# A change to a kernel

A Trainium2 kernel in raw Bass. Each change is traced through the code before it is run; then its result is given, and at the end why.

## The inputs

From the reference program:

~~~python
kernel_name = 'mk_gnn_preln_d4_gnn_r32_9aa2c1'
~~~

The reference program's inputs, by name, type and shape:

~~~text
x: float32 [3125, 256]
src: int32 [50000]
dst: int32 [50000]
edge_attr_5: float32 [50000, 5]
edge_weight: float32 [50000]
L0_gnn_edge_rep: float32 [6250, 256]
L0_gnn_W1: float32 [512, 256]
L0_gnn_g1: float32 [256]
L0_gnn_b1: float32 [256]
L0_gnn_W2a: float32 [256, 512]
L0_gnn_g2a: float32 [512]
L0_gnn_b2a: float32 [512]
L0_gnn_W2b: float32 [512, 256]
L0_gnn_g2b: float32 [256]
L0_gnn_b2b: float32 [256]
L0_gnn_epsilon: float32 []
L1_gnn_lin0_w: float32 [256, 256]
L1_gnn_lin0_b: float32 [256]
L1_gnn_conv_w: float32 [3, 256, 256]
L2_gnn_weight: float32 [256, 256]
L2_gnn_attn_l: float32 [4, 64]
L2_gnn_attn_r: float32 [4, 64]
L3_gnn_W1: float32 [256, 256]
L3_gnn_b1: float32 [256]
L3_gnn_W2: float32 [256, 256]
L3_gnn_b2: float32 [256]
L3_gnn_wa1: float32 [256]
L3_gnn_ba1: float32 [1]
L3_gnn_wa2: float32 [256]
L3_gnn_ba2: float32 [1]
~~~

## The kernel

This version passes the check below. Parts that the changes do not touch are left out, as marked.

~~~python
from contextlib import ExitStack
import concourse.bass as bass
from concourse import mybir
ALU = mybir.AluOpType
ACT = mybir.ActivationFunctionType
F32 = mybir.dt.float32
F32R = mybir.dt.float32r
BF16 = mybir.dt.bfloat16
F16 = mybir.dt.float16
U8 = mybir.dt.uint8
I32 = mybir.dt.int32
AX_X = mybir.AxisListType.X
P = 128
N = 3125
E = 50000
H = 256
NT = -(-N // P)
NP = NT * P
LAST = N - (NT - 1) * P
BLK = 448
NB = -(-N // BLK)
LD = NB * BLK
JH = H // P
NG = 7
NCH = 392
GRP = NCH // NG
NE = -(-E // P)
ROWS_E = E // P
LAST_E = E - ROWS_E * P
NBAT = NCH // 8
KS = 416
NPASS = KS // 8
KQ = KS // 2
PAT = 17152
assert GRP * NG == NCH and NBAT * 8 == NCH and NPASS * 8 == KS and (NCH * P + NT * (P - 1)) // P <= KS
BN_EPS = 1e-5
SPARE = NP * LD
TINY = 1e-20
HEADS = 4
OC = H // HEADS
# ... lines 41 to 44 left out
RING = 6
# ... lines 46 to 53 left out
LG = 5
# ... lines 55 to 59 left out
FRONT_BANKS = (0, 4, 5, 6, 7)
SORT_G = EARLY + -(-NBAT // 3)
LEFT = (GRP - SORT_G) * NG
# ... lines 63 to 74 stand in the diff
assert MID_W == PAIR_0 * 2 * NG and GRP % 2 == 0
class Signal:
    def __init__(self, sem):
        self.sem, self.n, self.extra = sem, 0, 0
    def on(self, ins, by=1):
        ins.then_inc(self.sem, by)
        self.n += by
        return self.n + self.extra
def wait(eng, sem, value):
    if isinstance(value, int) and value <= 0:
        return
    eng.wait_ge(sem, value)
# ... lines 87 to 130 left out
def gnn_kernel(nc, x, src, dst, edge_weight, edge_rep, W1, g1, b1, W2a, g2a, b2a, W2b, g2b, b2b,
# ... lines 132 to 145 left out
    with ExitStack() as ctx:
        def sb(name, shape, dt=F32):
            return ctx.enter_context(nc.sbuf_tensor(name, shape, dt))
        def sem(name):
            return ctx.enter_context(nc.semaphore(name))
# ... lines 151 to 157 stand in the diff
        tab_x = nc.dram_tensor("tab_x", (NP, XE), F32).ap()
        tab_l = nc.dram_tensor("tab_l", (NP, HEADS), F32).ap()
        counts_rows = counts[0:SPARE].rearrange("(r c) o -> r (c o)", c=LD)
        weights_rows = weights[0:SPARE].rearrange("(r c) o -> r (c o)", c=LD)
        W_ = NT * H
        reg_at = -(-nc.sbuf_base // 32) * 32
        reg = sb("reg", [P, 6 * W_])
        def rounded(name, at, n):
            return nc.alloc_sbuf_tensor_at(name, [P, n], F32R, offset=reg_at + 4 * at)
        def typed(name, at, n, dt):
            return nc.alloc_sbuf_tensor_at(name, [P, n], dt, offset=at)
        def view(at, *dims):
            n = 1
            for d in dims:
                n *= d
            v = reg[:, at:at + n]
            if len(dims) == 1:
                return v
            if len(dims) == 2:
                return v.rearrange("p (a b) -> p a b", a=dims[0])
            return v.rearrange("p (a b c) -> p a b c", a=dims[0], b=dims[1])
        RA, RB, RC, RD, RE, RF = (k * W_ for k in range(6))
        x_nat = view(RA, NT, H)
        g_nat = view(RB, NT, H)
# ... lines 182 to 186 left out
        zeros = ring_t[:, 0:BLK]
# ... lines 188 to 209 left out
        en, en_odd = view(RD, NT, H), view(RB, NT, H)
        F0 = RE
        unit_at = F0
        unit_hot = [typed(f"unit_hot{k}", reg_at + 4 * unit_at + 2 * k * 8 * P, 8 * P, BF16) for k in range(2)]
        at = F0 + 8 * P
        hot_s = [typed(f"hot_s{k}", reg_at + 4 * at + 2 * k * BLK, KS, BF16) for k in range(8)]; at += 4 * BLK
        hot_l = [typed(f"hot_l{k}", reg_at + 4 * at + 4 * k * P, 2 * P, BF16) for k in range(8)]; at += 8 * P
        lane, slot = view(at, NCH), view(at + NCH, NCH); at += 2 * NCH
        int_a, int_b = view(at, NCH).bitcast(I32), view(at + NCH, NCH).bitcast(I32); at += 2 * NCH
        mean_row = view(at, H); at += H
# ... lines 220 to 243 stand in the diff
        rows_at = (tuple(RF + DR + k * UW for k in range(ROWS)),) * 4 + (
            (RF + LD, RF + LD + UW, RD + ROWS * UW, RD + (ROWS + 1) * UW),)
        assert DR + ROWS * UW <= W_ and LD + 2 * UW <= W_ and (ROWS + 2) * UW <= W_
        supT, x0T, dinv_row = view(RD, JH, NP), view(RE, JH, NP), view(RF, DR)
        gT2 = view(RF, JH, NP)
# ... lines 249 to 275 left out
        t_hi, t_nlo, t_w, t_cell, t_c, t_wc, vals_c, pay1 = [table(k) for k in range(8)]
        dist = [dist0, pay1[:, 0:P]]
        cw4 = typed("cw4", wts_at + 4 * 8 * NCH, 4 * NCH, BF16)[:, :].rearrange("p (c f) -> p c f", f=4)
        assert 10 * NCH <= CONV
        ix_w = wts[:, CONV:CONV + NCH].bitcast(I32)
        vals_w = wts[:, CONV + NCH:CONV + 2 * NCH]
        ix_c = wts[:, CONV + 2 * NCH:CONV + 3 * NCH].bitcast(I32)
# ... lines 283 to 288 stand in the diff
        after_p = sb("after_p", [P, P])
        steps = sb("steps", [P, KS], F16)
        absg, nb_row = sb("absg", [P, H]), sb("nb_row", [P, H])
        tile_ix = sb("tile_ix", [P, KS], I32)
        consts = sb("consts", [P, 16])
        my_row, spare, k_col, t_col, neg_a = (
            consts[:, 0:1], consts[:, 1:1 + NG], consts[:, 8:12], consts[:, 12:16], sb("neg_a", [P, JH]))
# ... lines 296 to 304 left out
        sc = sb("sc", [P, 4, NT])
        dinv = sb("dinv", [P, NT])
# ... lines 307 to 309 left out
        el = sb("el", [P, NT, HEADS])
        al = sb("al", [P, NT, HEADS])
        am = sb("am", [P, 2, NT])
        cnt = am[:, 1, :]
# ... lines 314 to 322 stand in the diff
        memset_done, consts_ready, raw_ready, x_loaded, er_loaded, w_loaded, w1_loaded = names(
            "memset_done", "consts_ready", "raw_ready", "x_loaded", "er_loaded", "w_loaded", "w1_loaded")
        g_loaded, w1_signed, zeroed_c, zeroed_w, conv_loaded = names(
            "g_loaded", "w1_signed", "zeroed_c", "zeroed_w", "conv_loaded")
# ... lines 327 to 329 left out
        centred, tables_stored, cells_ready_cp, cells_stored, raw_cvt = names(
            "centred", "tables_stored", "cells_ready_cp", "cells_stored", "raw_cvt")
        totals_ready, scanned, tables_ready = names("totals_ready", "scanned", "tables_ready")
        hot_ready, sorted_n, low_ready, dist_ready, hw_ready, deg_done = names(
# ... lines 334 to 336 left out
        pair_loaded = [sem(f"pair_loaded{k}") for k in range(2)]
        pair_tested, pair_tot, pair_ready = names("pair_tested", "pair_tot", "pair_ready")
        r_loaded = [sem(f"r_loaded{k}") for k in range(2)]
        count_added, weight_added, pool_go = names("count_added", "weight_added", "pool_go")
        tile_col, tile_row, tile_ready = names("tile_col", "tile_row", "tile_ready")
        s_low_ready, s_ix_ready, low_T, low_copied, low_stored = names(
# ... lines 343 to 352 stand in the diff
        ring_used, att_sig, att_mul = sem("ring_used"), sem("att_sig"), sem("att_mul")
        rows_high, rows_low = sem("rows_high"), sem("rows_low")
        lhs_in, lhs_high, lhs_low = sem("lhs_in"), sem("lhs_high"), sem("lhs_low")
        bnn_var, bnn_std, bnn_scale, bnn_relu = sem("bnn_var"), sem("bnn_std"), sem("bnn_scale"), sem("bnn_relu")
        sup_tail = sem("sup_tail")
        gat_w_ready, xt_stored, gi_ready, gat_loaded, l_stored, x_plus = names(
            "gat_w_ready", "xt_stored", "gi_ready", "gat_loaded", "l_stored", "x_plus")
        edge_l = [sem(f"edge_l{s}") for s in range(NSPLIT)]
        edge_x = [sem(f"edge_x{s}") for s in range(NSPLIT)]
        gi_cleared = sem("gi_cleared")
        exp_in, exp_out = sem("exp_in"), sem("exp_out")
        late_rows, xi_ready, xj_ready, out_t, stored = names("late_rows", "xi_ready", "xj_ready", "out_t", "stored")
        tail0, x_added = sem("tail0"), sem("x_added")
        def nat(d, rows=NP):
            return d[0:(NT - 1) * P].rearrange("(t p) c -> p t c", p=P)
# ... lines 368 to 373 left out
        def bcast(v, n):
            return v.unsqueeze(2).to_broadcast([v.shape[0], v.shape[1], n])
        def empty_bank(eng, g, also=()):
            eng.wait_ge(filled, g + 1)
# ... lines 378 to 383 stand in the diff
        def unit(q):
            return q // PU, q % PU // GU, q % GU // 2, q % 2
# ... lines 386 to 395 left out
        def lhs_split(pi, part):
            return lhs_r[lhs_at[pi][part]][:, :].rearrange("p (t c) -> p t c", c=H)
# ... lines 398 to 403 left out
        def high_rows(q):
# ... lines 405 to 415 left out
            else:
                nc.scalar.activation(high, ring[q % RING][:, 0:w], ACT.Identity,
                                     scale=dinv[:, t:t + 1]).then_inc(rows_high, 1)
        def low_rows(q):
            pi, _, t, _ = unit(q)
            w = unit_width(q)
            rows, high, low = ring[q % RING][:, 0:w], rows_split(pi, q)[:, 0:w].bitcast(F32), low_part(q)[:, 0:w]
# ... lines 423 to 426 left out
            else:
                nc.vector.scalar_tensor_tensor(low, rows, dinv[:, t:t + 1], high, ALU.mult,
                                               ALU.subtract).then_inc(rows_low, 1)
# ... lines 430 to 438 left out
        def _(sp):
            sp.wait_ge(memset_done, 1)
            full = 3 * P * P
            for raw, dram in ((raw_dst, dst), (raw_src, src), (raw_w, edge_weight)):
                sp.dma_start(raw[:, 0:3, :], dram[0:full].rearrange("(b p e) -> p b e", p=P, e=P)).then_inc(raw_ready, 16)
                sp.dma_start(raw[0:ROWS_E - 3 * P, 3, :], dram[full:ROWS_E * P].rearrange("(p e) -> p e", e=P)).then_inc(raw_ready, 16)
# ... lines 445 to 455 stand in the diff
                    sp.dma_start(rows[t * P:(t + 1) * P].rearrange("r (a b) -> r a b", a=NB), wide).then_inc(zeroed, 16)
                sp.dma_start(flat[SPARE:SPARE + n * P].rearrange("(a p) o -> p (a o)", p=P), zeros[:, 0:n]).then_inc(zeroed, 16)
            sp.wait_ge(low_copied, 1)
            sp.dma_start(low_rows_d[0:3 * P].rearrange("(b p) e -> p b e", p=P),
                         low_sb[:, 0:3 * P].rearrange("p (b e) -> p b e", e=P)).then_inc(low_stored, 16)
            sp.dma_start(low_rows_d[3 * P:KS], low_sb[4 * P - KS:P, 3 * P:4 * P]).then_inc(low_stored, 16)
            sp.wait_ge(low_stored, 32)
            def load_cells(g):
                sp.wait_ge(same_ready, cells_free(g))
                k, _ = cells_slot(g)
                sp.dma_start(cells_b[k], cells[g * NG:(g + 1) * NG].rearrange("a e -> (a e)").unsqueeze(0).to_broadcast([P, NG * P])).then_inc(r_loaded[k], 16)
            def load_low(i):
                if i >= 2:
                    sp.wait_ge(oT_ready, i - 1)
                sp.dma_start(dr[i % 2][:, :], low_rows_d[8 * i:8 * i + 8].rearrange("a e -> (a e)").unsqueeze(0).to_broadcast([P, 8 * P])).then_inc(dr_loaded[i % 2], 16)
            def store_z(s):
# ... lines 472 to 478 stand in the diff
                if i + 2 < NPASS:
                    load_low(i + 2)
                store_z(2 * i)
                store_z(2 * i + 1)
                for q in range(4 * i, 4 * i + 4):
                    if TESTED.get(q, GRP) + 2 < GRP:
# ... lines 485 to 491 stand in the diff
                sp.dma_start(cells_b[i % 2], cells[g * NG:(g + 1) * NG].rearrange("a e -> (a e)").unsqueeze(0).to_broadcast([P, NG * P])).then_inc(pair_loaded[i % 2], 16)
            sp.wait_ge(same_ready, NG * GRP)
# ... lines 494 to 501 stand in the diff
            def load_unit(q):
                pi, gi, t, h = unit(q)
# ... lines 504 to 509 left out
            def stream(pi):
                if pi == 1:
                    sp.wait_ge(weight_added, 16 * NE)
# ... lines 513 to 560 left out
        def _(pool):
# ... lines 562 to 575 left out
            def add_count(k):
                if k % NG == 0:
                    pool.wait_ge(cells_ready, k // NG + 1)
                    wait(pool, count_added, 16 * k)
# ... lines 580 to 582 left out
            def add_weight(k):
                if k < MID_W and k % NG == 0:
                    pool.wait_ge(cells_ready, k // NG + 1)
                    wait(pool, weight_added, 16 * k)
# ... lines 587 to 590 left out
                    pool.sem_inc(pool_go, 1)
                pool.indirect_dma_start(weights, bass.IndirectOffsetOnAxis(ap=ix_w[:, k:k + 1], axis=0),
# ... lines 593 to 599 stand in the diff
            done_c = done_w = 0
            def add_counts(n):
                nonlocal done_c
                for k in range(done_c, min(NE, done_c + n)):
                    add_count(k)
                done_c = min(NE, done_c + n)
            def add_weights(n):
# ... lines 607 to 609 left out
                done_w = min(NE, done_w + n)
            pool.wait_ge(zeroed_c, 16 * (NT + 1))
            add_counts(W_FROM)
            pool.wait_ge(zeroed_w, 16 * (NT + 1))
            while done_c < C_FIRST:
# ... lines 615 to 626 stand in the diff
                add_counts(NG)
                add_weights(W_MID[k % len(W_MID)])
            assert done_w == MID_W
            add_weights(NE)
            pool.memset(i_src[:, :], N).then_inc(gi_cleared, 1)
            pool.memset(i_dst[:, :], N).then_inc(gi_cleared, 1)
            pool.wait_ge(gi_cleared, 2)
            full = (NT - 1) * P
            for ix, dram in ((i_src, src), (i_dst, dst)):
                pool.dma_start(ix[:, 0:NT - 1], dram[0:full].rearrange("(t p) -> p t", p=P)).then_inc(gi_ready, 16)
                pool.dma_start(ix[0:LAST, NT - 1:NT], dram[full:N].unsqueeze(1)).then_inc(gi_ready, 16)
            pool.wait_ge(gi_ready, 64)
            pool.wait_ge(l_stored, 16)
            for s in range(NSPLIT):
                for t in range(s * LG, (s + 1) * LG):
                    pool.indirect_dma_start(el[:, t, :], None, tab_l,
                                            bass.IndirectOffsetOnAxis(ap=i_src[:, t:t + 1], axis=0)).then_inc(edge_l[s], 16)
# ... lines 644 to 651 left out
        def _(act):
# ... lines 653 to 655 left out
            def layernorm(k, before=lambda q: None, stage=None, dest=None):
                def apply(q):
                    act.wait_ge(ln_scale, k * (NT // LG) + q + 1)
                    for t in range(q * LG, (q + 1) * LG):
                        act.activation(g_nat[:, t, :], x_nat[:, t, :], ACT.Relu, bias=sc[:, 3, t:t + 1],
                                       scale=sc[:, 2, t:t + 1]).then_inc(ln_out, 1)
# ... lines 662 to 707 left out
            def load_cells(g):
                wait(act, same_ready, cells_free(g))
                k, _ = cells_slot(g)
                act.dma_start(cells_b[k], cells[g * NG:(g + 1) * NG].rearrange("a e -> (a e)").unsqueeze(0).to_broadcast([P, NG * P])).then_inc(r_loaded[k], 16)
# ... lines 712 to 722 left out
            load_cells(2)
            copy_pairs("P", g_nat)
# ... lines 725 to 733 stand in the diff
                for c in range(8 * i, 8 * i + 8):
                    wait(act, sorted_n, c - 7)
                    h, u = hot_l[c % 8], unit_hot[i % 2][:, c % 8 * P:(c % 8 + 1) * P]
                    act.activation(h[:, 0:P], u, ACT.Copy, scale=pay1[:, c:c + 1])
                    act.activation(h[:, P:2 * P], u, ACT.Copy, scale=pay2[:, c:c + 1]).then_inc(lanes_ready, 1)
                if i % 3 == 0:
# ... lines 740 to 759 stand in the diff
            def high_lhs(pi, s, dest, got):
                act.wait_ge(lhs_in, lhs_step(pi, s))
                act.activation(dest, got, ACT.Copy).then_inc(lhs_high, 1)
            def high_step(pi, s):
                ts = slice(s * LG, (s + 1) * LG)
                got = en if pi == 0 else view(lhs_at[pi][1], NT, H)
# ... lines 766 to 773 left out
            for stage, dest, nj in (("h2", h2T, 2 * JH), ("h3", h3T, JH)):
                if stage == "h3":
                    act.wait_ge(filled, number["h2", (2 * JH - 1, NB - 1)] + 1)
                for j in range(nj):
# ... lines 778 to 784 left out
                    for b in range(NB):
                        act.activation(dest[:, j, b * BLK:(b + 1) * BLK], dest[:, j, b * BLK:(b + 1) * BLK], ACT.Relu,
                                       bias=sc[:, 3, j:j + 1], scale=sc[:, 2, j:j + 1]).then_inc(bnn_relu, 1)
# ... lines 788 to 791 left out
            for j in range(JH):
                for b in range(NB):
                    bank = empty_bank(act, number["x0", (j, b)])
                    emptied(act.activation(x0T[:, j, b * BLK:(b + 1) * BLK], bank[:, 0:BLK], ACT.Relu,
                                           bias=vec[:, V0["lin0_b"] + j:V0["lin0_b"] + j + 1]))
# ... lines 797 to 815 left out
            for j in range(JH):
                for b in range(NB):
                    bank = empty_bank(act, number["xi", (j, b)])
                    emptied(act.activation(xiT[:, j, b * BLK:(b + 1) * BLK], bank[:, 0:BLK], ACT.Identity,
                                           bias=vec[:, V0["ab1"] + j:V0["ab1"] + j + 1]))
            for b in range(NB):
                bank = empty_bank(act, number["a1", (b,)])
                emptied(act.activation(a1row[:, b * BLK:(b + 1) * BLK], bank[:, 0:BLK], ACT.Identity,
                                       bias=epsc[:, 1:2]))
# ... lines 825 to 841 left out
        def _(pe):
# ... lines 843 to 987 left out
            for b, o in enumerate((0, P, 2 * P, KS - P)):
                m = pe.transpose(ps[6][:, b * P:(b + 1) * P], s_low[:, o:o + P], ident[:, :])
            m.then_inc(low_T, 1)
            pe.wait_ge(tile_ready, 1)
            pe.wait_ge(low_copied, 1)
# ... lines 993 to 998 stand in the diff
                    pe.wait_ge(z_ready, q - 1)
                if q % 4 == 0:
# ... lines 1001 to 1010 stand in the diff
                pe.wait_ge(low_ready, c + 1)
                pe.matmul(deg_bank[:, 0:2 * NT], low[c % 4], hw[c // 8 % 2][:, c % 8, :], start=(c == 0), stop=(c == NCH - 1),
                          skip_group_check=True).then_inc(deg_done, 1)
# ... lines 1014 to 1037 stand in the diff
                for q in range(4 * i, 4 * i + 4):
                    wait(pe, en_added, 2 * (q - 3))
                    for k in (2 * q, 2 * q + 1):
# ... lines 1041 to 1046 stand in the diff
                for y in range(NG):
                    for k in range(NG):
                        o = (k * NG + y) * P
                        m = pe.matmul(pair_bank_w[i % 2][:, 4 * y:4 * y + 4], cross[i % 2][:, o:o + P],
                                      cw4[:, (2 * (PAIR_0 + i) + 1) * NG + k, :], start=(k == 0), stop=(k == NG - 1),
                                      skip_group_check=True)
# ... lines 1053 to 1102 left out
        def _(v):
            step = Signal(ctx.enter_context(nc.semaphore("dve_step")))
            loop_signals = [step]
            def do(ins):
                v.wait_ge(step.sem, step.on(ins))
# ... lines 1108 to 1141 left out
            def max_zero(t):
                return v.tensor_scalar(t, t, 0.0, None, ALU.max)
# ... lines 1144 to 1193 left out
            def group_cells(g):
                v.wait_ge(same_tot, g + 1)
                gs = slice(g * NG, (g + 1) * NG)
                got = tot_bank[:, 0:4 * NG].rearrange("p (k f) -> p k f", f=4)
# ... lines 1198 to 1208 left out
            for t in range(NT):
                wait(v, totals_ready, t - 1)
                v.tensor_scalar(masks[:, t % 2 * NCH:(t % 2 + 1) * NCH], t_hi, float(t), None, ALU.is_equal, ALU.add,
                                accum_out=tot[:, t:t + 1]).then_inc(totals_ready, 1)
            do(v.tensor_copy(cols_ps, cols[:, :]))
# ... lines 1214 to 1220 stand in the diff
            do(v.tensor_scalar(sign, sign, 2.0, -1.0, ALU.mult, ALU.add))
            do(v.tensor_tensor(absg[:, :], absg[:, :], sign, ALU.mult))
            v.wait_ge(w1_loaded, 16)
            v.tensor_tensor(w1[:, :, :], w1[:, :, :], sign.unsqueeze(1).to_broadcast([P, 2 * JH, H]), ALU.mult).then_inc(w1_signed, 1)
# ... lines 1225 to 1245 left out
            for t in range(NT):
# ... lines 1247 to 1251 left out
                last = v.copy_predicated(pos, mask_t, scan[t % 2])
# ... lines 1253 to 1261 left out
            def centre(k, nat_t):
                bank = empty_bank(v, number["mean", (k,)])
                v.tensor_scalar(mean_row, bank[:, 0:H], 1.0 / N, None, ALU.mult).then_inc(drained_v, 1)
                after(number["mean", (k,)])
                v.tensor_tensor(nat_t, nat_t, mean_row.unsqueeze(1).to_broadcast([P, NT, H]), ALU.subtract).then_inc(centred, 1)
                v.wait_ge(centred, k + 1)
            def one_hots(i):
                wait(v, lanes_ready, 8 * (i - 1))
                v.tensor_tensor(unit_hot[i % 2][:, :].rearrange("p (k e) -> p k e", k=8), cols_ps.unsqueeze(1).to_broadcast([P, 8, P]),
                                bcast(lane[:, 8 * i:8 * i + 8], P), ALU.is_equal).then_inc(unit_ready, 1)
                for c in range(8 * i, 8 * i + 8):
                    wait(v, sorted_n, c - 7)
# ... lines 1274 to 1279 stand in the diff
                wait(v, deg_done, 8 * (i - 1))
                cs, h = slice(8 * i, 8 * i + 8), hw[i % 2]
                do(v.tensor_tensor(h[:, :, NT:2 * NT], cols_ps[:, 0:NT].unsqueeze(1).to_broadcast([P, 8, NT]), bcast(t_hi[:, cs], NT),
                                   ALU.is_equal))
                v.tensor_tensor(h[:, :, 0:NT], h[:, :, NT:2 * NT], bcast(t_w[:, cs], NT), ALU.mult).then_inc(hw_ready, 1)
            for i in range(NBAT):
# ... lines 1286 to 1288 left out
                if i == 33:
                    v.wait_ge(q_high_ready, 1)
                    v.tensor_tensor(q_low[:, :], q_nat.rearrange("p t c -> p (t c)"), lhs_r[RB][:, :].bitcast(F32), ALU.subtract).then_inc(q_ready, 1)
# ... lines 1292 to 1297 left out
            v.wait_ge(sorted_n, NCH)
# ... lines 1299 to 1303 left out
            v.tensor_scalar(s_low, sort_bank[1][:, 0:KS], -1.0, None, ALU.add).then_inc(s_low_ready, 1)
            v.wait_ge(tile_row, 1)
            v.tensor_copy(tile_ix[0:1, :], ps[7][0:1, 0:KS]).then_inc(tile_ready, 1)
            v.wait_ge(low_T, 1)
            v.tensor_copy(low_sb[:, :], ps[6][:, :]).then_inc(low_copied, 1)
            v.wait_ge(zeroed_c, 16 * (NT + 1))
            v.wait_ge(zeroed_w, 16 * (NT + 1))
            def destination_T(i):
# ... lines 1312 to 1382 stand in the diff
                                ALU.is_equal).then_inc(hotd_ready, 1)
            def messages(i):
                v.wait_ge(z_loaded[i % 3], 16 * (i // 3 + 1))
# ... lines 1386 to 1396 stand in the diff
                    v.wait_ge(m_sum, q + 1)
                    wait(v, en_added, k - 1)
                    at_t = (en, en_odd)[k % 2][:, bass.ds(tiles[k % 8], 1), :]
# ... lines 1400 to 1405 stand in the diff
                for k in range(NG):
                    c = (2 * (PAIR_0 + i) + 1) * NG + k
# ... lines 1408 to 1410 left out
            def pair_cells(i):
# ... lines 1412 to 1414 left out
                got = pair_bank_w[i % 2][:, 0:4 * NG].rearrange("p (k f) -> p k f", f=4)
# ... lines 1416 to 1439 left out
            def edge_new(s):
                for t in range(s * LG, (s + 1) * LG):
                    last = v.scalar_tensor_tensor(en[:, t, :], nb_row[:, :], cnt[:, t:t + 1], en[:, t, :], ALU.mult, ALU.subtract)
# ... lines 1443 to 1464 left out
            for r, (stage, src_T, nj, gam, bet) in enumerate((("h2", h2T, 2 * JH, "g2a", "b2a"), ("h3", h3T, JH, "g2b", "b2b"))):
                for j in range(nj):
                    for b in range(NB):
                        v.wait_ge(drained_a, nth[number[stage, (j, b)]])
                        last = v.bn_stats(stats[:, j * NB + b, :], src_T[:, j, b * BLK:min(N, (b + 1) * BLK)])
# ... lines 1470 to 1637 left out
~~~

## The check

Each version is built for the chip and then run in the instruction-level simulator with its race detector on. The run must end, and the outputs must be finite and agree with the reference within bounds. A version can fail by a data race, a semaphore race, a deadlock, NaN or inf, wrong values, a read of memory that it has not written, or a refusal by the build. The simulator fills memory that was never written with NaN and refuses most reads of bytes that still belong to an earlier tile.

## Change 1, to the kernel above

~~~diff
--- before.py
+++ after.py
@@ -63,12 +63,14 @@
 TESTS = [range(q * LEFT // KQ, (q + 1) * LEFT // KQ) for q in range(KQ)]
 TESTED = {q: SORT_G + n // NG for q in range(KQ) for n in TESTS[q] if n % NG == NG - 1}
 assert len(TESTED) == GRP - SORT_G
-ZS, SQ = 8, 4
+ZS = 8
+ZW = 2 * H + 8
+P_PART = 7
 C_FIRST = 112
-C_PER = 1
-W_FROM, W_PER, W_MID = 42, 7, (7, 7, 4, 3, 7)
+C_EVERY = 8
+W_FROM, W_PER, W_MID = 42, 7, (4,) * 15 + (3,)
 FIRST_W = -(-max(0, C_FIRST - W_FROM) // NG) * W_PER
-LEFT_C = -(-(NE - -(-(C_FIRST + KS // 4 * C_PER) // NG) * NG) // NG)
+LEFT_C = -(-(NE - -(-(C_FIRST + KS // C_EVERY) // NG) * NG) // NG)
 MID_W = -(-FIRST_W // NG) * NG + sum(W_MID[k % len(W_MID)] for k in range(LEFT_C))
 PAIR_0 = -(-MID_W // (2 * NG))
 PAIRS = GRP // 2 - PAIR_0
@@ -151,7 +153,7 @@
         ctx.enter_context(nc.allow_non_contiguous_dma(reason="channel vectors onto partitions"))
         counts = nc.dram_tensor("counts", (SPARE + NG * P, 1), F32).ap()
         weights = nc.dram_tensor("weights", (SPARE + 2 * NG * P, 1), F32).ap()
-        tab_p = nc.dram_tensor("tab_p", (NP, H), F32).ap()
+        tab_p = nc.dram_tensor("tab_p", (NP, 2 * H), F32).ap()
         zbuf = nc.dram_tensor("zbuf", (P, KS, H), F32).ap()
         cells = nc.dram_tensor("cells", (NCH, P), F32).ap()
         low_rows_d = nc.dram_tensor("low_rows_d", (KS, P), BF16).ap()
@@ -220,24 +222,31 @@
         assert at <= F0 + W_
         tmp_s = [view(at + k * KS, KS) for k in range(2)]; at += 2 * KS
         low_sb = typed("low_sb", reg_at + 4 * at, 4 * P, BF16); at += 2 * P
-        assert at <= F0 + 11264
-        gp = view(F0, 8, H)
-        Z_AT = F0 + 8 * H
-        zz = [view(Z_AT + k * 2 * H, 2 * H) for k in range(ZS)]
-        zsq = [view(Z_AT + (ZS + k) * 2 * H, 2 * H) for k in range(SQ)]
-        assert (ZS + SQ) * 2 * H <= 24 * H
-        def z_both(q):
-            return view(Z_AT + q % ZS * 2 * H, 2, (ZS + q % SQ - q % ZS) * 2 * H)[:, :, 0:2 * H]
-        zsum = view(F0, 4 * H)
-        dr = [typed(f"dr{k}", reg_at + 4 * (F0 + 32 * H) + 2 * k * 8 * P, 8 * P, BF16) for k in range(2)]
-        oT = [rounded(f"oT{k}", F0 + 36 * H + k * 8 * P, 8 * P) for k in range(2)]
+        low_sb_end = at
+        at = F0 + 28 * H
+        p_high_r = [rounded(f"p_high_r{k}", at + k * P_PART * H, P_PART * H) for k in range(2)]
+        p_high = [t[:, :].bitcast(F32).rearrange("p (t c) -> p t c", c=H) for t in p_high_r]
+        assert low_sb_end <= at and at + 2 * P_PART * H <= 6 * W_ - NG * P
+        gp_r = rounded("gp_r", F0, 8 * 2 * H)
+        gp = gp_r[:, :].bitcast(F32).rearrange("p (k c) -> p k c", c=2 * H)
+        Z_AT = F0 + 16 * H
+        zz = [view(Z_AT + k * ZW, ZW) for k in range(ZS)]
+        def z_rows(q):
+            return view(Z_AT + q % ZS * ZW + 2, 2, H + 2)[:, :, 0:H]
+        at = Z_AT + ZS * ZW
+        dr = [typed(f"dr{k}", reg_at + 4 * at + 2 * k * 8 * P, 8 * P, BF16) for k in range(2)]
+        at += 8 * P
+        oT = [rounded(f"oT{k}", at + k * 8 * P, 8 * P) for k in range(2)]
+        at += 2 * 8 * P
+        ident_r = rounded("ident_r", at, P)
+        assert at + P <= 6 * W_ - NG * P and at >= F0 + 28 * H + 2 * P_PART * H
         at = F0 + 44 * H
         low = [view(at + k * P, P) for k in range(4)]
         dist0 = view(at + 4 * P, P)
         assert at + 5 * P <= 6 * W_ - NG * P
         zin = [view(F0 + 8 * H + k * 8 * H, 8, H) for k in range(3)]
         hot_d = [view(F0 + k * 8 * P, 8, P) for k in range(2)]
-        var_t, mean_t = view(F0, H), view(F0 + H, H)
+        diag_t = view(F0, JH, P)
         uT, h2T, h3T = view(RD, JH, NP), view(RE, 2 * JH, NP), view(RD, JH, NP)
         lhs_at = ((RB, RE), (RB, RC), (RB, RC), (RB, RC), (RB, RE))
         DR = (NB - 1) * BLK
@@ -283,6 +292,8 @@
         s_ix = w1_flat[:, 0:KS].bitcast(I32)
         s_low = w1_flat[:, KS:2 * KS]
         ident = sb("ident", [P, P])
+        bn_c = sb("bn_c", [P, 8, JH])
+        g_col, b_col = sb("g_col", [P, JH]), sb("b_col", [P, JH])
         ones = sb("ones", [P, P])
         cols = sb("cols", [P, P])
         prior = sb("prior", [P, P])
@@ -314,9 +325,9 @@
         banks = ctx.enter_context(nc.psum_tensor("banks", [P, 8 * 512], F32))
         ps = [banks[:, k * 512:(k + 1) * 512] for k in range(8)]
         pair_bank_w = (ps[1], ps[6])
-        deg_bank, tot_bank, stat_bank, sort_bank = ps[0], ps[1], ps[4], (ps[4], ps[5])
+        deg_bank, tot_bank, stat_bank, sort_bank = ps[0], ps[1], (ps[6], ps[7]), (ps[4], ps[5])
         mask, cols_ps = banks[:, 2 * 512:2 * 512 + NG * P], banks[:, 2 * 512 + NG * P:4 * 512]
-        nb_ps, zacc = ps[2][:, 0:H], banks[:, 6 * 512:8 * 512]
+        nb_ps = ps[2][:, 0:H]
         assert NG * P + P == 2 * 512
         def names(*given):
             return [sem(n) for n in given]
@@ -343,10 +354,11 @@
             "s_low_ready", "s_ix_ready", "low_T", "low_copied", "low_stored")
         gathered = [sem(f"gathered{k}") for k in range(8)]
         dr_loaded = [sem(f"dr_loaded{k}") for k in range(2)]
-        oT_ready, zq_done, z_ready, sq_ready, z_acc = names("oT_ready", "zq_done", "z_ready", "sq_ready", "z_acc")
+        oT_ready, zq_done, z_ready, z_acc, pads_ready = names("oT_ready", "zq_done", "z_ready", "z_acc", "pads_ready")
+        p_high_ready, p_low_ready, p_stored = names("p_high_ready", "p_low_ready", "p_stored")
         z_stored = [sem(f"z_stored{k}") for k in range(ZS // 2)]
-        stat_done, bn_var, bn_std, edge_bn, deg_var, deg_std, abs_a, a_cols, gT_scaled = names(
-            "stat_done", "bn_var", "bn_std", "edge_bn", "deg_var", "deg_std", "abs_a", "a_cols", "gT_scaled")
+        bn_var, bn_std, deg_var, deg_std, nb_ready, nb_rows, gT_scaled = names(
+            "bn_var", "bn_std", "deg_var", "deg_std", "nb_ready", "nb_rows", "gT_scaled")
         z_loaded = [sem(f"z_loaded{k}") for k in range(3)]
         hotd_ready, msg_ready, m_sum, en_added = names("hotd_ready", "msg_ready", "m_sum", "en_added")
         ring_full = [sem(f"ring_full{k}") for k in range(RING)]
@@ -378,6 +390,8 @@
             return ps[bank_of[g]]
         def tiles_of(key, per):
             return range(key[-1] * per, min(NT, key[-1] * per + per))
+        p_parts = [range(a, min(NT, a + P_PART)) for a in range(0, NT, P_PART)]
+        TABLE_STORES = 1 + len(p_parts) + 2 + 3
         passes = ["agg0", "agg10", "agg11", "agg12", "agg3"]
         GU = 2 * NT
         PU = len(GROUPS) * GU
@@ -445,11 +459,13 @@
                 sp.dma_start(raw[ROWS_E - 3 * P:ROWS_E - 3 * P + 1, 3, 0:LAST_E],
                              dram[ROWS_E * P:E].unsqueeze(0)).then_inc(raw_ready, 16)
             sp.dma_start(absg[:, :], g1.unsqueeze(0).to_broadcast([P, H])).then_inc(g_loaded, 16)
-            sp.dma_start(nb_row[:, :], b1.unsqueeze(0).to_broadcast([P, H])).then_inc(g_loaded, 16)
+            sp.dma_start(g_col[:, :], g1.rearrange("(j p) -> p j", p=P)).then_inc(g_loaded, 16)
+            sp.dma_start(b_col[:, :], b1.rearrange("(j p) -> p j", p=P)).then_inc(g_loaded, 16)
             sp.dma_start(epsc[:, 0:1], epsilon.unsqueeze(0).to_broadcast([P, 1])).then_inc(g_loaded, 16)
             sp.dma_start(w1[:, :, :], W1.rearrange("(j p) n -> p j n", p=P)).then_inc(w1_loaded, 16)
             sp.wait_ge(memset_done, 2)
-            sp.dma_start(tab_p[N:NP], zeros[0:NP - N, 0:H]).then_inc(tables_stored, 16)
+            sp.dma_start(tab_p[N:NP].rearrange("r (a b) -> r a b", a=2),
+                         zeros[0:NP - N, 0:H].unsqueeze(1).to_broadcast([NP - N, 2, H])).then_inc(tables_stored, 16)
             wide = zeros.unsqueeze(1).to_broadcast([P, NB, BLK])
             for rows, flat, zeroed, n in ((counts_rows, counts, zeroed_c, NG), (weights_rows, weights, zeroed_w, 2 * NG)):
                 for t in range(NT):
@@ -472,7 +488,7 @@
                 sp.wait_ge(z_ready, 2 * s + 2)
                 for q in (2 * s, 2 * s + 1):
                     sp.dma_start(zbuf[:, 2 * q:2 * q + 2, :],
-                                 zz[q % ZS].rearrange("p (a c) -> p a c", c=H)).then_inc(z_stored[s % (ZS // 2)], 16)
+                                 z_rows(q)).then_inc(z_stored[s % (ZS // 2)], 16)
             load_low(0)
             load_low(1)
             for i in range(NPASS):
@@ -485,7 +501,6 @@
                         load_cells(TESTED[q] + 2)
             for s in range(ZS // 2):
                 sp.wait_ge(z_stored[s], 32 * len(range(s, KQ // 2, ZS // 2)))
-            sp.wait_ge(z_acc, KQ)
             def load_pair(i):
                 wait(sp, pair_tested, NG * (i - 1))
                 g = 2 * (PAIR_0 + i)
@@ -494,8 +509,8 @@
             load_pair(0)
             load_pair(1)
             for i in range(NPASS):
-                if i == 2:
-                    sp.wait_ge(stat_done, 1)
+                if i == 0:
+                    sp.wait_ge(z_acc, KQ)
                 if i >= 3:
                     sp.wait_ge(m_sum, 4 * (i - 2))
                 sp.dma_start(zin[i % 3], zbuf[:, 8 * i:8 * i + 8, :]).then_inc(z_loaded[i % 3], 16)
@@ -593,7 +608,7 @@
                                         vals_w[:, k:k + 1], None, compute_op=ALU.add).then_inc(weight_added, 16)
             def gather(k):
                 if k >= 8 and k % 2 == 0:
-                    pool.wait_ge(z_ready, (k - 8) // 2 + 1)
+                    pool.wait_ge(zq_done, (k - 8) // 2 + 1)
                     pool.sem_inc(pool_go, 1)
                 pool.indirect_dma_start(gp[:, k % 8, :], None, tab_p,
                                         bass.IndirectOffsetOnAxis(ap=s_ix[:, k:k + 1], axis=0)).then_inc(gathered[k % 8], 16)
@@ -615,12 +630,12 @@
                 add_counts(NG)
                 add_weights(W_PER)
             pool.wait_ge(s_ix_ready, 1)
-            pool.wait_ge(tables_stored, 16 * 4)
+            pool.wait_ge(tables_stored, 16 * TABLE_STORES)
             pool.sem_inc(pool_go, 1)
             for k in range(KS):
                 gather(k)
-                if k % 4 == 3:
-                    add_counts(C_PER)
+                if k % C_EVERY == C_EVERY - 1:
+                    add_counts(1)
             add_counts(-done_c % NG)
             add_weights(-done_w % NG)
             for k in range(-(-(NE - done_c) // NG)):
@@ -725,9 +740,27 @@
             load_cells(3)
             load_cells(5)
             act.wait_ge(centred, 1)
-            act.dma_start(nat(tab_p), g_nat[:, 0:NT - 1, :]).then_inc(tables_stored, 16)
-            act.dma_start(tab_p[(NT - 1) * P:(NT - 1) * P + 48], g_nat[0:48, NT - 1, :]).then_inc(tables_stored, 16)
-            act.dma_start(tab_p[(NT - 1) * P + 48:N], g_nat[48:LAST, NT - 1, :]).then_inc(tables_stored, 16)
+            def store_rows(got, t0, part):
+                cs = slice(part * H, (part + 1) * H)
+                end = t0 + got.shape[1]
+                full = min(end, NT - 1)
+                act.dma_start(tab_p[t0 * P:full * P, cs].rearrange("(t p) c -> p t c", p=P),
+                              got[:, 0:full - t0, :]).then_inc(tables_stored, 16)
+                if end == NT:
+                    o, k = full * P, full - t0
+                    act.dma_start(tab_p[o:o + 48, cs], got[0:48, k, :]).then_inc(tables_stored, 16)
+                    act.dma_start(tab_p[o + 48:N, cs], got[48:LAST, k, :]).then_inc(tables_stored, 16)
+            for k, ts in enumerate(p_parts):
+                n = len(ts)
+                if k >= 2:
+                    act.wait_ge(tables_stored, 16 * k)
+                act.activation(p_high_r[k % 2][:, 0:n * H].rearrange("p (t c) -> p t c", c=H),
+                               g_nat[:, ts[0]:ts[-1] + 1, :], ACT.Copy).then_inc(p_high_ready, 1)
+                act.wait_ge(p_high_ready, k + 1)
+                wait(act, p_low_ready, k - 1)
+                store_rows(p_high[k % 2][:, 0:n, :], ts[0], 0)
+            act.wait_ge(p_low_ready, len(p_parts))
+            store_rows(lhs_split(0, 0).bitcast(F32), 0, 1)
             load_cells(4)
             for i in range(NBAT):
                 act.wait_ge(unit_ready, i + 1)
@@ -740,20 +773,27 @@
                     load_cells(EARLY + i // 3 + 2)
                 if i == 30:
                     act.wait_ge(centred, 2)
-                    act.wait_ge(tables_stored, 16 * 4)
+                    act.wait_ge(tables_stored, 16 * TABLE_STORES)
                     act.activation(lhs_r[RB][:, :], q_nat, ACT.Copy).then_inc(q_high_ready, 1)
             for i in range(NPASS):
                 for q in range(4 * i, 4 * i + 4):
-                    act.wait_ge(z_ready, q + 1)
-                    act.activation(zsq[q % SQ], zz[q % ZS], ACT.Square).then_inc(sq_ready, 1)
-                    for c in (2 * q, 2 * q + 1) if i < NBAT else ():
-                        act.activation(dist[c % 2], cols[:, :], ACT.Abs, bias=t_nlo[:, c:c + 1]).then_inc(dist_ready, 1)
-                        act.wait_ge(dist_ready, c + 1)
-                        wait(act, deg_done, c - 3)
-                        act.activation(low[c % 4], dist[c % 2], ACT.Relu, bias=1.0, scale=-1.0).then_inc(low_ready, 1)
-            act.wait_ge(g_loaded, 48)
+                    act.wait_ge(zq_done, q + 1)
+                    if q == 0:
+                        act.wait_ge(pads_ready, 1)
+                    if q >= ZS:
+                        act.wait_ge(z_stored[q // 2 % (ZS // 2)], 32 * (q // ZS))
+                        act.wait_ge(z_acc, q - ZS + 1)
+                    act.activation(z_rows(q), ps[4 + q % 2].rearrange("p (a c) -> p a c", c=H), ACT.Copy).then_inc(z_ready, 1)
+            act.wait_ge(g_loaded, 64)
             act.wait_ge(bn_var, 1)
-            act.activation(var_t, var_t, ACT.Sqrt).then_inc(bn_std, 1)
+            act.activation(bn_c[:, 3, :], bn_c[:, 2, :], ACT.Sqrt).then_inc(bn_std, 1)
+            for c in range(NCH):
+                if c % 8 == 0:
+                    wait(act, m_sum, 4 * (c // 8 - 1))
+                act.activation(dist[c % 2], cols[:, :], ACT.Abs, bias=t_nlo[:, c:c + 1]).then_inc(dist_ready, 1)
+                act.wait_ge(dist_ready, c + 1)
+                wait(act, deg_done, c - 3)
+                act.activation(low[c % 4], dist[c % 2], ACT.Relu, bias=1.0, scale=-1.0).then_inc(low_ready, 1)
             act.wait_ge(deg_var, 1)
             act.activation(sc[:, 1, :], sc[:, 0, :], ACT.Sqrt).then_inc(deg_std, 1)
             act.activation(gT[:, :, :], gT[:, :, :], ACT.Identity, scale=epsc[:, 3:4]).then_inc(gT_scaled, 1)
@@ -993,6 +1033,7 @@
             pe.wait_ge(q_ready, 1)
             q_high = lhs_r[RB][:, :].rearrange("p (t c) -> p t c", c=H)
             q_lo = q_low[:, :].rearrange("p (t c) -> p t c", c=H)
+            gp_rows = gp_r[:, :].rearrange("p (k c) -> p k c", c=2 * H)
             tiles = [None] * KS
             def add_q(q):
                 if q >= 2:
@@ -1001,10 +1042,25 @@
                     pe.wait_ge(oT_ready, q // 4 + 1)
                     tiles[2 * q:2 * q + 8] = [pe.value_load(tile_ix[0:1, k:k + 1], min_val=0, max_val=NT - 1) for k in range(2 * q, 2 * q + 8)]
                 for k in (2 * q, 2 * q + 1):
+                    pe.wait_ge(gathered[k % 8], 16 * (k // 8 + 1))
+                bank, s = ps[4 + q % 2], 2 * q % 8
+                for part in range(2):
+                    pe.matmul(bank[:, 0:2 * H], ident_r[:, :], gp_rows[:, s:s + 2, part * H:(part + 1) * H],
+                              start=part == 0, stop=False, skip_group_check=True)
+                for k in (2 * q, 2 * q + 1):
                     for part in (q_high, q_lo):
-                        m = pe.matmul(ps[4 + q % 2][:, k % 2 * H:(k % 2 + 1) * H], oT[q // 4 % 2][:, k % 8 * P:(k % 8 + 1) * P],
-                                      part[:, bass.ds(tiles[k], 1), :], start=part is q_high, stop=part is q_lo)
+                        m = pe.matmul(bank[:, k % 2 * H:(k % 2 + 1) * H], oT[q // 4 % 2][:, k % 8 * P:(k % 8 + 1) * P],
+                                      part[:, bass.ds(tiles[k], 1), :], start=False, stop=part is q_lo, skip_group_check=True)
                 m.then_inc(zq_done, 1)
+            def square_sums(q):
+                pe.wait_ge(z_ready, q + 1)
+                for k in range(2):
+                    for j in range(JH):
+                        o = 2 + k * (H + 2) + j * P
+                        a = o - 2 if j == 0 else o
+                        m = pe.matmul(stat_bank[j][:, 0:P + 2], zz[q % ZS][:, o:o + P], zz[q % ZS][:, a:a + P + 2],
+                                      start=(q == 0 and k == 0), stop=(q == KQ - 1 and k == 1))
+                m.then_inc(z_acc, 1)
             def degrees(c):
                 if c % 8 == 0:
                     pe.wait_ge(hw_ready, c // 8 + 1)
@@ -1014,24 +1070,19 @@
             for i in range(NPASS):
                 for q in range(4 * i, 4 * i + 4):
                     add_q(q)
-                    if i and i <= NBAT:
-                        degrees(2 * q - 8)
-                        degrees(2 * q - 7)
+                    if q >= 2:
+                        square_sums(q - 2)
                     if q - 2 in TESTED:
                         group_totals(TESTED[q - 2])
+            square_sums(KQ - 2)
+            square_sums(KQ - 1)
             for q in (KQ - 2, KQ - 1):
                 if q in TESTED:
                     group_totals(TESTED[q])
-            pe.wait_ge(z_acc, KQ + 1)
-            for part in range(2):
-                for k in range(2):
-                    o = (2 * part + k) * H
-                    m = pe.matmul(stat_bank[:, part * H:(part + 1) * H], ones[:, :], zsum[:, o:o + H], start=(k == 0), stop=(k == 1))
-            m.then_inc(stat_done, 1)
-            pe.wait_ge(abs_a, 1)
+            pe.wait_ge(nb_ready, 1)
             for j in range(JH):
-                m = pe.transpose(ps[5][:, j * P:(j + 1) * P], absg[:, j * P:(j + 1) * P], ident[:, :])
-            m.then_inc(a_cols, 1)
+                m = pe.matmul(nb_ps[:, j * P:(j + 1) * P], bn_c[:, 7, j:j + 1].to_broadcast([P, P]), ident[:, :], start=True, stop=True)
+            m.then_inc(nb_rows, 1)
             for i in range(NPASS):
                 pe.wait_ge(hotd_ready, i + 1)
                 pe.wait_ge(msg_ready, i + 1)
@@ -1041,6 +1092,9 @@
                         m = pe.matmul(ps[4 + q % 4][:, k % 2 * H:(k % 2 + 1) * H], hot_d[i % 2][:, k % 8, :], zin[i % 3][:, k % 8, :],
                                       start=True, stop=True)
                     m.then_inc(m_sum, 1)
+                    if i < NBAT:
+                        degrees(2 * q)
+                        degrees(2 * q + 1)
             def pair_totals(i):
                 pe.wait_ge(pair_tested, NG * (i + 1))
                 wait(pe, pair_ready, i - 1)
@@ -1214,7 +1268,7 @@
             do(v.memset(mask[:, 0:(NG - 1) * P], 1.0))
             do(v.tensor_copy(mask[:, (NG - 1) * P:NG * P], prior[:, :]))
             equal_group(0)
-            v.wait_ge(g_loaded, 48)
+            v.wait_ge(g_loaded, 64)
             sign = scan[0][:, 0:H]
             v.tensor_scalar(epsc[:, 3:4], epsc[:, 0:1], 1.0, None, ALU.add)
             do(v.tensor_scalar(sign, absg[:, :], 0.0, None, ALU.is_ge))
@@ -1274,6 +1328,12 @@
                     v.tensor_scalar(hot_s[c % 8][:, :], steps[:, :], slot[:, c:c + 1], None, ALU.is_equal).then_inc(hot_ready, 1)
             for k, nat_t in enumerate((g_nat, q_nat)):
                 centre(k, nat_t)
+            do(v.tensor_copy(ident_r[:, :], ident[:, :]))
+            for k, ts in enumerate(p_parts):
+                tiles_k = slice(ts[0], ts[-1] + 1)
+                v.wait_ge(p_high_ready, k + 1)
+                v.tensor_tensor(lhs_split(0, 0)[:, tiles_k, :], g_nat[:, tiles_k, :], p_high[k % 2][:, 0:len(ts), :],
+                                ALU.subtract).then_inc(p_low_ready, 1)
             group_cells(2)
             equal_group(3)
             def degree_rows(i):
@@ -1312,71 +1372,47 @@
                 v.wait_ge(dr_loaded[i % 2], 16 * (i // 2 + 1))
                 wait(v, zq_done, 4 * (i - 1))
                 v.tensor_scalar(oT[i % 2][:, :], dr[i % 2][:, :], my_row, None, ALU.is_equal).then_inc(oT_ready, 1)
-            def add_z(q):
-                for k in (2 * q, 2 * q + 1):
-                    v.wait_ge(gathered[k % 8], 16 * (k // 8 + 1))
-                v.wait_ge(zq_done, q + 1)
-                wait(v, z_stored[q // 2 % (ZS // 2)], 32 * (q // ZS))
-                k = 2 * q % 8
-                v.tensor_tensor(zz[q % ZS], ps[4 + q % 2],
-                                gp[:, k:k + 2, :].rearrange("p a c -> p (a c)"), ALU.add).then_inc(z_ready, 1)
-            zacc2 = zacc.rearrange("p (a b) -> p a b", a=2)
-            def sum_z(q):
-                v.wait_ge(sq_ready, q + 1)
-                if q == 0:
-                    v.tensor_copy(zacc2, z_both(0)).then_inc(z_acc, 1)
-                    return
-                v.wait_ge(z_acc, q)
-                v.tensor_tensor(zacc2, zacc2, z_both(q), ALU.add).then_inc(z_acc, 1)
+            z_ring = view(Z_AT, ZS, ZW)
+            v.memset(z_ring[:, :, 0:2], 1.0)
+            v.memset(z_ring[:, :, H + 2:H + 4], 1.0)
+            v.memset(z_ring[:, :, 2 * H + 4:2 * H + 6], 1.0).then_inc(pads_ready, 1)
             destination_T(0)
             for i in range(NPASS):
                 if i + 1 < NPASS:
                     destination_T(i + 1)
-                if i < NBAT:
-                    degree_rows(i)
                 for q in range(4 * i, 4 * i + 4):
-                    add_z(q)
-                    if q >= 2:
-                        sum_z(q - 2)
                     if q - 4 in TESTED:
                         group_cells(TESTED[q - 4])
                     for n in TESTS[q]:
                         equal_cells(SORT_G + n // NG, n % NG)
-            sum_z(KQ - 2)
-            sum_z(KQ - 1)
-            v.wait_ge(z_acc, KQ)
-            v.tensor_copy(zsum, zacc).then_inc(z_acc, 1)
             v.memset(en, 0.0)
             v.memset(en_odd, 0.0)
             for q in range(KQ - 4, KQ):
                 if q in TESTED:
                     group_cells(TESTED[q])
-            v.wait_ge(stat_done, 1)
-            do(v.tensor_scalar(mean_t, stat_bank[:, 0:H], 1.0 / E, None, ALU.mult))
-            do(v.tensor_tensor(var_t, mean_t, mean_t, ALU.mult))
-            do(v.scalar_tensor_tensor(var_t, stat_bank[:, H:2 * H], 1.0 / E, var_t, ALU.mult, ALU.subtract))
-            do(max_zero(var_t))
-            v.tensor_scalar(var_t, var_t, BN_EPS, None, ALU.add).then_inc(bn_var, 1)
-            v.wait_ge(deg_done, NCH)
-            do(v.tensor_copy(cnt, deg_bank[:, NT:2 * NT]))
-            do(v.tensor_scalar(dinv[:, :], deg_bank[:, 0:NT], 0.0, None, ALU.is_gt))
-            do(v.tensor_tensor(sc[:, 2, :], deg_bank[:, 0:NT], dinv[:, :], ALU.mult))
-            do(v.tensor_tensor(sc[:, 2, :], sc[:, 2, :], dinv[:, :], ALU.subtract))
-            v.tensor_scalar(sc[:, 0, :], sc[:, 2, :], 1.0, None, ALU.add).then_inc(deg_var, 1)
+            v.wait_ge(z_acc, KQ)
+            mean_c, sq_c, var_c, std_c, a_c, ra_c, bt_c, nb_c = (bn_c[:, k, :] for k in range(8))
+            for j in range(JH):
+                o = 2 if j == 0 else 0
+                v.tensor_tensor(diag_t[:, j, :], stat_bank[j][:, o:o + P], ident[:, :], ALU.mult)
+                last = v.tensor_scalar(mean_c[:, j:j + 1], stat_bank[j][:, 0:1] if j == 0 else stat_bank[j][:, P:P + 1], 1.0 / E, None, ALU.mult)
+            do(last)
+            do(v.tensor_reduce(sq_c, diag_t, AX_X, ALU.add))
+            do(v.tensor_tensor(var_c, mean_c, mean_c, ALU.mult))
+            do(v.scalar_tensor_tensor(var_c, sq_c, 1.0 / E, var_c, ALU.mult, ALU.subtract))
+            do(max_zero(var_c))
+            v.tensor_scalar(var_c, var_c, BN_EPS, None, ALU.add).then_inc(bn_var, 1)
+            do(v.tensor_scalar(bt_c, g_col[:, :], 0.0, None, ALU.is_ge))
+            do(v.tensor_scalar(bt_c, bt_c, 2.0, -1.0, ALU.mult, ALU.add))
+            do(v.tensor_tensor(bt_c, g_col[:, :], bt_c, ALU.mult))
             v.wait_ge(bn_std, 1)
-            do(v.reciprocal(var_t, var_t))
-            do(v.tensor_tensor(absg[:, :], absg[:, :], var_t, ALU.mult))
-            v.tensor_scalar(absg[:, :], absg[:, :], TINY, None, ALU.max).then_inc(abs_a, 1)
-            v.wait_ge(abs_a, 1)
-            do(v.reciprocal(var_t, absg[:, :]))
-            do(v.tensor_tensor(nb_row[:, :], nb_row[:, :], var_t, ALU.mult))
-            do(v.tensor_tensor(nb_row[:, :], mean_t, nb_row[:, :], ALU.subtract))
-            do(v.tensor_copy(nb_ps, nb_row[:, :]))
-            v.wait_ge(deg_std, 1)
-            do(v.reciprocal(sc[:, 2, :], sc[:, 1, :]))
-            do(v.tensor_tensor(dinv[:, :], dinv[:, :], sc[:, 2, :], ALU.mult))
-            v.wait_ge(a_cols, 1)
-            do(v.tensor_scalar(neg_a[:, :], ps[5][:, 0:H].rearrange("p (j c) -> p j c", j=JH)[:, :, 0], -1.0, None, ALU.mult))
+            do(v.reciprocal(a_c, std_c))
+            do(v.tensor_tensor(a_c, bt_c, a_c, ALU.mult))
+            do(v.tensor_scalar(a_c, a_c, TINY, None, ALU.max))
+            do(v.reciprocal(ra_c, a_c))
+            do(v.tensor_tensor(nb_c, b_col[:, :], ra_c, ALU.mult))
+            v.tensor_tensor(nb_c, mean_c, nb_c, ALU.subtract).then_inc(nb_ready, 1)
+            do(v.tensor_scalar(neg_a[:, :], a_c, -1.0, None, ALU.mult))
             def destinations(i):
                 wait(v, m_sum, 4 * (i - 1))
                 v.tensor_tensor(hot_d[i % 2], cols_ps.unsqueeze(1).to_broadcast([P, 8, P]), bcast(s_low[:, 8 * i:8 * i + 8], P),
@@ -1386,11 +1422,16 @@
                 v.tensor_tensor(zin[i % 3], zin[i % 3], nb_ps.unsqueeze(1).to_broadcast([P, 8, H]),
                                 ALU.max).then_inc(msg_ready, 1)
             destinations(0)
+            degree_rows(0)
+            v.wait_ge(nb_rows, 1)
+            do(v.tensor_copy(nb_row[:, :], nb_ps))
             messages(0)
             for i in range(NPASS):
                 if i + 1 < NPASS:
                     destinations(i + 1)
                     messages(i + 1)
+                if i + 1 < NBAT:
+                    degree_rows(i + 1)
                 tiles = [v.value_load(tile_ix[0:1, k:k + 1], min_val=0, max_val=NT - 1) for k in range(8 * i, 8 * i + 8)]
                 for k in range(8 * i, 8 * i + 8):
                     q = k // 2
@@ -1400,6 +1441,15 @@
                     v.tensor_tensor(at_t, at_t, ps[4 + q % 4][:, k % 2 * H:(k % 2 + 1) * H].unsqueeze(1), ALU.add).then_inc(en_added, 1)
             v.wait_ge(en_added, KS)
             do(v.tensor_tensor(en, en, en_odd, ALU.add))
+            v.wait_ge(deg_done, NCH)
+            do(v.tensor_copy(cnt, deg_bank[:, NT:2 * NT]))
+            do(v.tensor_scalar(dinv[:, :], deg_bank[:, 0:NT], 0.0, None, ALU.is_gt))
+            do(v.tensor_tensor(sc[:, 2, :], deg_bank[:, 0:NT], dinv[:, :], ALU.mult))
+            do(v.tensor_tensor(sc[:, 2, :], sc[:, 2, :], dinv[:, :], ALU.subtract))
+            v.tensor_scalar(sc[:, 0, :], sc[:, 2, :], 1.0, None, ALU.add).then_inc(deg_var, 1)
+            v.wait_ge(deg_std, 1)
+            do(v.reciprocal(sc[:, 2, :], sc[:, 1, :]))
+            do(v.tensor_tensor(dinv[:, :], dinv[:, :], sc[:, 2, :], ALU.mult))
             def pair_tests(i):
                 v.wait_ge(pair_loaded[i % 2], 16 * (i // 2 + 1))
                 wait(v, pair_tot, i - 1)
~~~

### Trace

1. The diff, in order.
 - Constants: `ZS`, `ZW` = 520, `P_PART` = 7, `C_EVERY`, `W_MID`, `LEFT_C`.
 - `tab_p` widens to 2H columns.
 - The layout from `F0` is redrawn: `p_high_r`, `gp_r`, `zz`, `dr`, `oT`, `ident_r`, `diag_t`. `bn_c`, `g_col`, `b_col` are new.
 - `stat_bank` becomes ps[6], ps[7]. `zacc` goes.
 - Semaphores: `pads_ready`, `p_high_ready`, `p_low_ready`, `nb_ready`, `nb_rows` come; `sq_ready`, `stat_done`, `edge_bn`, `abs_a`, `a_cols` go. `p_stored` is named.
 - SP: channel loads, the zero rows of `tab_p`, `z_rows` stores, the `z_acc` wait moved.
 - Pool: `gather` waits `zq_done`, tables wait 16*TABLE_STORES.
 - ACT: high parts into `p_high`, low stores, z evacuation, degrees moved later.
 - PE: identity matmuls, `square_sums`, `nb_rows`, degrees in the message loop.
 - DVE: `ident_r`, low parts, pad memsets, per-column statistics, later degree work.

2. Do the constants still satisfy the asserts? KS = 416 and NE = 391. FIRST_W is 70. C_FIRST + 416//8 = 164, rounded to 168, so LEFT_C = ceil(223/7) = 32. Two trips of `W_MID` sum to 126, so MID_W = 196 and PAIR_0 = 14. 14*14 = 196 meets the assert.

3. Does the layout pass its asserts? W_ = 6400. Relative to F0, the front buffers end at 5664 after `mean_row`. `tmp_s` takes 832, to 6496; `low_sb` takes 6496..6752. `p_high` is 7168..10752. `gp_r` is 0..4096, `zz` 4096..8256, `dr` 8256..9280, `oT` 9280..11328, `ident_r` 11328..11456. The limit is 11904. All asserts hold. `low` at 11264 overlaps `oT` and `ident_r`, but ACT writes `low` only after its last `zq_done` wait reached KQ, so PE is done with both.

4. Is the store count right? `p_parts` are 7, 7, 7 and 4 tiles. The first three stores are one DMA each; the last is three; the low store is three; the zero rows are one. The total is 10, and TABLE_STORES = 1 + 4 + 2 + 3 = 10. Closed for the final waits.

5. Who keeps `p_high[0]` alive until its readers finish? ACT writes it for k=0 and stores it, then writes `p_high[1]` and stores it. At k=2 it does `act.wait_ge(tables_stored, 16 * k)`, that is 32, then the activation writes `p_high[0]`. Only after that comes `wait(act, p_low_ready, k - 1)`.
 DVE reads `p_high[k % 2]` in its subtraction and then increments `p_low_ready`. At the k=2 write, ACT's earlier waits on this semaphore had values -1 and 0, which `wait` drops. So the read of part 0 has no edge to the overwrite by part 2. At k=3 the write of `p_high[1]` follows a wait for 1 only, while part 1 needs 2.
 Does another wait supply the edge? `centred >= 1` is raised by `centre(0)`, before DVE runs `centre(1)`, copies `ident_r` and starts the low parts. The stores on `tables_stored` issued before the wait at k=2 do not depend on DVE's subtraction. No edge exists: a write-after-read race between ACT and DVE, and part 0's low words may be formed from part 2's high words.

6. Is the store's own read of `p_high[0]` covered by the value 32? By then the increments outstanding are SP's zero store, store 0 and store 1, 48 in all. Zero store plus engine counts from stores 0 and 1 together reach 32 with store 0 unfinished. The Trainium skill's DMA page says completion is not FIFO per issuing engine and that engine counts from two DMAs sharing a semaphore can fill a threshold. So this wait can be met by different increments as well, and the overwrite also races with a DMA read.

7. Is the in-place low part safe otherwise? `lhs_split(0, 0)` is RB, which is `g_nat`. ACT reads a part before `p_high_ready`, and DVE waits `p_high_ready` k+1 before rewriting it. The low store waits for all four. `q_high` later overwrites RB after 160 on `tables_stored`. This closes.

8. Do the pad memsets hit live bytes? They write, per slot, words 0..1, 258..259 and 516..517. Slot 4 starts at 4096 + 4*520 = 6176, so its last pad is at 6692..6693. Slot 5 starts at 6696. Both lie in `low_sb` 6496..6752.
 SP reads `low_sb` in its two stores after `low_copied`. DVE raises `low_copied`, waits `zeroed_c` and `zeroed_w`, then issues the memsets before `destination_T(0)`. The wait that follows from the finished stores is `dr_loaded`, inside `destination_T(0)`, too late. Words 196, 197, 200 and 201 are in bf16 block 3, which is stored from partition 96 up. This is a second unordered pair, DMA read against DVE write.

9. Is the z product sound? Each bank gets the identity matmul with start over all 512 columns, then parts with start=False. The PSUM page of the Trainium skill states that a set bit makes these add. Bank reuse waits `z_ready` q-1; `gp` reuse waits `zq_done`. ACT reuses a `zz` slot after `z_stored` and `z_acc`.

10. Is the moments window right? For slot row 0, j=1 reads words 130..260, data plus pads 258..259; row 1, j=0 reads 258..388; j=1 reads 388..518, ending in pads. Column sums land at columns 0 and P, as `mean_c` reads them. Closed by the arithmetic.

11. Degrees: PE waits `low_ready`, and `hw_ready` rises in step with `degree_rows(i + 1)` during the message loop. ACT's `m_sum` throttle of 4*(c//8 - 1) trails it. `hot_d` and `dist` raise no new wait cycle in the printed lines.

12. Weighing. Step 5 is unordered on every schedule, since no printed wait joins DVE's read to ACT's overwrite; step 8 is a second pair of the same kind. Step 6 is also a semaphore ambiguity and could be the label instead, as its wait stands just before the overwrite. The forecast is a data race on `p_high` during the table split.

Verdict before the run: it fails with a data race (chance of passing: 5 in 100).

### Result

The version failed with a semaphore race.

~~~text
SemaphoreRace: Activation (I-6481) waits for semaphore $120 tables_stored >= 32, which can be met by SP (I-114) (incremented it to 16), Activation (I-6476) (incremented it to 32) and also by Activation (I-6476) (incremented it to 32), Activation (I-6479) (incremented it to 48): on hardware the wait may pass after either.
~~~

## Trying a fix

Step 6 found it. I-6481 is the wait at k=2; I-114 is SP's zero-row store, I-6476 and I-6479 are ACT's stores of parts 0 and 1. The threshold 16 * k leaves out SP's 16, so 16 * (k + 1) must be awaited.

~~~diff
--- before.py
+++ after.py
@@ -754,9 +754,9 @@
                 n = len(ts)
                 if k >= 2:
-                    act.wait_ge(tables_stored, 16 * k)
+                    act.wait_ge(tables_stored, 16 * (k + 1))
+                wait(act, p_low_ready, k - 1)
                 act.activation(p_high_r[k % 2][:, 0:n * H].rearrange("p (t c) -> p t c", c=H),
                                g_nat[:, ts[0]:ts[-1] + 1, :], ACT.Copy).then_inc(p_high_ready, 1)
                 act.wait_ge(p_high_ready, k + 1)
-                wait(act, p_low_ready, k - 1)
                 store_rows(p_high[k % 2][:, 0:n, :], ts[0], 0)
             act.wait_ge(p_low_ready, len(p_parts))
@@ -1373,4 +1373,5 @@
                 wait(v, zq_done, 4 * (i - 1))
                 v.tensor_scalar(oT[i % 2][:, :], dr[i % 2][:, :], my_row, None, ALU.is_equal).then_inc(oT_ready, 1)
+            v.wait_ge(low_stored, 32)
             z_ring = view(Z_AT, ZS, ZW)
             v.memset(z_ring[:, :, 0:2], 1.0)
@@ -1386,4 +1387,5 @@
                     for n in TESTS[q]:
                         equal_cells(SORT_G + n // NG, n % NG)
+            v.wait_ge(zq_done, KQ)
             v.memset(en, 0.0)
             v.memset(en_odd, 0.0)
~~~

Thresholds 48 and 64 need every store issued so far. The p_low_ready wait now precedes the overwrite, and low_stored orders the pads. The added zq_done wait keeps the en_odd memset behind PE's reads of q_high in RB. The producers need nothing that DVE does later in the printed lines, so a deadlock looks unlikely. The main risk is the moved degree work: hw and other buffers placed in left-out lines may overlap the message phase. Chance of passing: 66 in 100.

The patched version passed the check.

The run confirms that the three hunks together pass; the patched version was not run on a chip. The patch cures the fault. It gives up overlap: at k=2 ACT also waits for SP's zero rows and store 1. The try's words "leaves out SP's 16" are only part of what the message shows: its first way to reach 32 counts SP's increment and store 0's, and the increment left over is store 1's. Its "must be awaited" is too strong: a semaphore per slot of `p_high` would also do. The hunks with `low_stored`, `p_low_ready` and `zq_done` were not tested alone. The forecast's worry about `hw` guessed at left-out lines.

## Why change 1 failed

An increment that a wait did not count is safe when it is ordered after the wait, or after the increments that the wait counted. Store 1's increment is ordered after neither: ACT issues store 1 before the wait at k=2, and nothing makes store 1 wait for store 0 or for SP's zero store to complete. In the first kernel every printed wait on `tables_stored` took the full total, 16 * 4.

A chip could be harmed: by the Trainium skill's DMA page, completion is not FIFO per issuing engine, so ACT may overwrite `p_high[0]` while store 0 still reads it. Not run.

The trace in hindsight. Step 6 found the cause; step 12 misranked it. ACT executes `act.wait_ge(tables_stored, 16 * k)` before the overwriting activation, so the wait is judged before the race of step 5 can exist. Step 12 noted that order and still put the data race first.

Steps 5 and 8 name further pairs, which no run reported. The patched version orders both: `wait(act, p_low_ready, k - 1)` now precedes the activation, and `v.wait_ge(low_stored, 32)` precedes the pad memsets.

No step followed the waits lost with `add_z` and `sum_z`. DVE's last `zq_done` wait is in `destination_T(51)`, for 200 of 208. Then `v.memset(en_odd, 0.0)` writes RB, where PE's `q_high` may still be read: likely a third race, which no run reported. Formerly `add_z` waited `zq_done` for every q. The patched version puts `v.wait_ge(zq_done, KQ)` before both memsets.

To carry over. When a change adds a partial-count wait on a semaphore shared by several DMAs, count every increment that is not ordered after the wait. If the total exceeds the threshold, the wait is safe only when each increment that it does not count is ordered after those that it counts. Judge that wait before the access behind it.
